# A change to a kernel

A Trainium2 kernel in raw Bass. Each change is traced through the code before it is run; then its result is given, and at the end why.

## The kernel

This version passes the check below. Parts that the changes do not touch are left out, as marked.

~~~python
from contextlib import ExitStack
import concourse.bass as bass
from concourse import mybir
F32 = mybir.dt.float32
F16 = mybir.dt.float16
BF16 = mybir.dt.bfloat16
ALU = mybir.AluOpType
ACT = mybir.ActivationFunctionType
AX = mybir.AxisListType
P = 128
BATCH, TOK, DM, CTX_TOK, CTX_DIM = 16, 256, 256, 120, 128
LANES = 3
SETS = 2
HEADS = 16
NT = TOK // P
KT = DM // P
EPS = 1e-5
EXPERTS, TOP_EXPERTS, TOP_DIM, TOP_K = 8, 16, 64, 4
HID = 1024
NEG = -1.0e30
LOW, MARK = -3.0e38, 3.0e38
RING = 3
PBUF = 4
PBUF32 = 2
MBUF = 4
# ... lines 26 to 32 stand in the diff
EXACT_LAG = 2
PV_LAG = 4
class Attn:
    def __init__(self, name, dim, keys, scale, causal=False, keep_after=False, splat=False):
        self.name, self.dim, self.keys, self.scale = name, dim, keys, scale
        self.causal, self.keep_after, self.splat = causal, keep_after, splat
        self.tiles = HEADS * dim // P
# ... lines 40 to 53 left out
class Counts:
    def __init__(self):
        self.increments, self.awaited = {}, {}
    def one(self, sem):
        self.increments[sem.num] = self.increments.get(sem.num, 0) + 1
        return 1
    def sent(self, sem):
        return self.increments.get(sem.num, 0)
    def upcoming(self, engine, sem, n=1):
        key = (str(engine.engine), sem.num)
        self.awaited[key] = self.awaited.get(key, 0) + n
        return self.awaited[key]
# ... lines 66 to 73 left out
def phase_order():
    phases, at, started = [], {}, 0
    for lane in LANE_ORDER:
        k, b = at.get(lane, (len(ATTNS), None))
# ... lines 78 to 80 left out
        at[lane] = k + 1, b
    return phases
LANE = {b: lane for _, b, lane in phase_order()}
PHASES = [(k, b) for k, b, _ in phase_order()]
PHASE = {kb: p for p, kb in enumerate(PHASES)}
NEXT = {b: min((n for n in LANE if n > b and LANE[n] == LANE[b]), default=None) for b in LANE}
ORDER = [(k, b, h) for k, b in PHASES for h in heads_of(ATTNS[k])]
STEPS = len(ORDER) + PV_LAG
TAIL = len(ATTNS)
def low_on_pool(g):
    return g % PAIR == 1 and not ATTNS[ORDER[g][0]].keep_after
def ends_group(a, h):
    return h % a.group == a.group - 1 or h == HEADS - 1
CHAINS = [(k, b) for k in range(TAIL + 1) for b in range(BATCH)]
TURNS = 4
TURNS_OF_PHASE = HEADS // PAIR * TURNS
# ... lines 97 to 112 left out
def places(k, b):
    if k > 0:
        first = PHASE[k - 1, b] + 1
        for stage, at in EARLY[k]:
            yield stage, first * TURNS_OF_PHASE + at
    last = PHASE[k, b] - 1 if k < TAIL else first + 1
    late = LATE_SOON[k] if k > 0 and last == first else LATE.get(k, LATE_OTHER)
    for stage, at in late:
        yield stage, last * TURNS_OF_PHASE + at
PLACE = {(chain, stage): at for chain in CHAINS for stage, at in places(*chain)}
FIRST_CHAIN = (0, PHASES[0][1])
def has_stage(engine, stage):
    if stage in VECTOR_ONLY:
        return engine == "vector"
    return stage != "ctx" or engine in ("vector", "gpsimd")
def timetable(engine):
    table = {}
    for (chain, stage), at in sorted(PLACE.items(), key=lambda item: (item[1], item[0][0][0])):
        if chain != FIRST_CHAIN and has_stage(engine, stage):
            table.setdefault(at, []).append(chain)
    return table
TIMETABLE = {engine: timetable(engine) for engine in ENGINES}
def turn(engine, between, n, m):
    for chain in TIMETABLE[engine].get(n // PAIR * TURNS + m, ()):
        next(between[chain])
def finish(engine, between):
    for at in sorted(TIMETABLE[engine]):
        if at >= STEPS // PAIR * TURNS:
            for chain in TIMETABLE[engine][at]:
                next(between[chain])
def z_of(k, b):
    return (PHASE[k - 1, b] + 1) % 2
def decoder(nc, io, out):
    with ExitStack() as ctx:
        def sb(name, shape, dt=F32):
            return ctx.enter_context(nc.sbuf_tensor(name, shape, dt))
        def semaphore(name):
            return ctx.enter_context(nc.semaphore(name))
        def pair(name, tiles, n, partitions=P):
            return sb(name, [partitions, 2, tiles, n], F16)
        w_qkv0 = pair("w_qkv0", KT, 3 * DM)
# ... lines 154 to 158 left out
        w_exp = pair("w_exp", EXPERTS * KT, DM)
# ... lines 160 to 186 left out
        ident_h = sb("ident_h", [P, P], F16)
# ... lines 188 to 199 left out
        x = [sb(f"x{s}", [P, NT, DM]) for s in range(LANES)]
        xa = [sb(f"xa{s}", [P, NT, DM]) for s in range(LANES)]
        z = [sb(f"z{s}", [P, NT, DM]) for s in range(2)]
        cx = [sb(f"cx{s}", [P, CTX_DIM]) for s in range(LANES)]
        cxT = [t[:, 0:CTX_TOK] for t in cx]
# ... lines 205 to 216 left out
        xT, yT, xoT = inT[:, :, 0:KT, :], inT[:, :, KT:2 * KT, :], oT[:, :, 0:KT, :]
# ... lines 218 to 243 left out
        staged = [semaphore(f"staged{b}") for b in range(STAGING)]
        high_made = semaphore("high_made")
        low_made = semaphore("low_made")
        s_const = semaphore("s_const")
        a_full, v_full, o_full = semaphore("a_full"), semaphore("v_full"), semaphore("o_full")
        a_done, v_done, o_done = semaphore("a_done"), semaphore("v_done"), semaphore("o_done")
        x_in = [semaphore(f"x{s}_in") for s in range(LANES)]
        c_in = [semaphore(f"c{s}_in") for s in range(LANES)]
# ... lines 252 to 257 left out
        z_ready = [semaphore(f"z_ready{s}") for s in range(LANES)]
# ... lines 259 to 268 left out
        out_done = [semaphore(f"out{s}_done") for s in range(2)]
        counts = Counts()
        one, sent, upcoming, bank_of = counts.one, counts.sent, counts.upcoming, counts.bank_of
        def load(e, i, dst, src):
            e.dma_start(dst, src).then_inc(w_ready[i], 16)
            w_count[i] += 16
        def rows(ap, kt):
# ... lines 276 to 286 stand in the diff
            step_t, step_n = max(1, 512 // n), min(n, 512)
            for t in range(0, tiles, step_t):
                nt = min(step_t, tiles - t)
# ... lines 290 to 295 stand in the diff
        for n in range(EXPERTS):
            add_weight(w_exp, io["expert_w"][n], n * KT)
        for w, name in ((w_qkv2, "qkv2"), (w_o2, "o2")):
            add_weight(w, io[name])
        for a in range(2):
            for w, name in ((w_aq, f"wq{a}"), (w_ak, f"wk{a}"), (w_av, f"wv{a}"), (w_li1, f"li1_{a}"),
                            (w_li2, f"li2_{a}"), (w_li3, f"li3_{a}")):
# ... lines 303 to 311 stand in the diff
                load(e, 0, dlt[:, 1], io["deltas_t"].rearrange("(t p) d -> p t d", p=P))
                load(e, 0, s_small[:, 0:2], io["log_scales"])
                load(e, 0, s_small[:, 2:4], io["log_amps"])
                load(e, 0, s_small[:, 4:5], spread_row(io["movement"]))
                load(e, 0, s_small[:, 5:6], spread_row(io["temperature"]))
                load(e, 0, p32[0:EXPERTS, 1, 0:DM], io["expert_b"])
                load(e, 1, r_router[:, :], spread_row(io["router_b"]))
                load(e, 1, bq2[:, :], io["bqkv2"])
                for r, name in enumerate(("bo2", "li1_b0", "li1_b1", "li3_b0", "li3_b1")):
                    load(e, 0, p32[BROW + r:BROW + r + 1, 0, 0:DM], io[name].rearrange("(a n) -> a n", a=1))
                load(e, 1, r_route[:, :], spread_row(io["route"]))
                for a in range(2):
                    for dst, src in ((gx, "lnx_g"), (bx, "lnx_b"), (gy, "lny_g"), (by, "lny_b"),
                                     (g3, "ln3_g"), (b3, "ln3_b"), (b_li2, "li2_b")):
                        load(e, 1, dst[a][:, :], io[f"{src}{a}"])
# ... lines 327 to 336 stand in the diff
            def _(e):
                g = nc.gpsimd
                made = [0]
                def step(instruction):
                    made[0] += 1
                    instruction.then_inc(s_const, 1)
                    e.wait_ge(s_const, made[0])
                for t in (ident, ident_h, mask_k, mask_q):
# ... lines 345 to 347 left out
                for t in (ident, ident_h):
# ... lines 349 to 372 left out
                step(g.memset(pv[:, :, :], -1.0))
                step(g.memset(gm[:, :, :], 0.0))
            n_const = len("ident ident_h mask_k mask_q".split()) + 4 + 2 + 6
            s_act = semaphore("s_act")
            s_dv = semaphore("s_dv")
            @block.scalar
            def _(e):
# ... lines 380 to 389 stand in the diff
                made = [0]
                def step(instruction):
                    made[0] += 1
                    instruction.then_inc(s_dv, 1)
                    e.wait_ge(s_dv, made[0])
                e.wait_ge(s_const, n_const)
                e.wait_ge(w_ready[0], w_count[0])
# ... lines 397 to 399 left out
                step(v.tensor_tensor(s_small[:, 6:8], s_small[:, 6:8], s_small[:, 6:8], ALU.mult))
                step(v.tensor_scalar(s_small[:, 6:8], s_small[:, 6:8], 1e-8, None, ALU.add))
                step(v.reciprocal(s_small[:, 6:8], s_small[:, 6:8]))
                step(v.tensor_scalar(inv_var[:, :], s_small[:, 6:8], -0.5, None, ALU.mult))
                step(v.tensor_scalar(s_small[:, 10:11], s_small[:, 10:11], 1.0, None, ALU.add))
                step(v.reciprocal(s_small[:, 10:11], s_small[:, 10:11]))
                step(v.tensor_scalar(dlt[:, :, :, :], dlt[:, :, :, :], s_small[:, 10:11], 0.2, ALU.mult, ALU.mult))
                step(v.tensor_tensor(cen[:, :, :, :], cen[:, :, :, :], dlt[:, :, :, :], ALU.add))
                step(v.tensor_tensor(dlt[:, 0], cen[:, 0], cen[:, 0], ALU.mult))
                step(v.tensor_reduce(w_bias[:, :], dlt[:, 0], AX.X, ALU.add))
                step(v.tensor_tensor(w_bias[:, :], w_bias[:, :], inv_var[:, :], ALU.mult))
                step(v.tensor_scalar(s_small[:, 5:6], s_small[:, 5:6], 0.1, 10.0, ALU.max, ALU.min))
                step(v.reciprocal(s_small[:, 5:6], s_small[:, 5:6]))
                step(v.tensor_scalar(s_small[:, 8:10], s_small[:, 8:10], s_small[:, 5:6], None, ALU.mult))
                for o in range(2):
                    step(v.tensor_reduce(parity[:, o:o + 1], block16[:, o::2, 0], AX.X, ALU.add))
                    step(v.tensor_scalar(k_scale[:, o], s_small[:, 8:10], parity[:, o:o + 1], None, ALU.mult))
                step(v.tensor_scalar(cen[:, 1], cen[:, 1], -2.0, None, ALU.mult))
                for t in range(KT):
                    step(v.tensor_tensor(minus2c[:, t].rearrange("p (h s) -> p h s", s=16), block16[:, :, :],
                                         cen[:, 1, t:t + 1, :].broadcast_to([P, 8, 16]), ALU.mult))
                step(v.tensor_scalar(b_rows[:, 0, :], p32[BROW:BROW + 5, 0, 0:DM], W_SCALE, None, ALU.mult))
                step(v.scalar_tensor_tensor(b_rows[:, 1, :], p32[BROW:BROW + 5, 0, 0:DM], W_SCALE, b_rows[:, 0, :],
                                            ALU.mult, ALU.subtract))
                step(v.tensor_scalar(g_rows[:, 0, :], p32[GROW:GROW + 2, 0, :], W_SCALE, None, ALU.mult))
                step(v.scalar_tensor_tensor(g_rows[:, 1, :], p32[GROW:GROW + 2, 0, :], W_SCALE, g_rows[:, 0, :],
                                            ALU.mult, ALU.subtract))
# ... lines 427 to 437 stand in the diff
                return freed[what]
            def was_split(*what):
                return ready[what]
            def has_high(*what):
                return high.get(what, freed[what])
            def low_made_of(g):
                on_pool = low_on_pool(g)
                return pp_ready if on_pool else ps_ready, sum(low_on_pool(m) == on_pool for m in range(g + 1))
            def loads_of(b):
                return sum(LANE[n] == LANE[b] for n in range(b + 1))
# ... lines 448 to 450 left out
            def _(e):
                mm = nc.tensor.matmul
# ... lines 453 to 471 left out
                def product_of_banks(o, stationary, moving, halves, start):
                    for half, split_half in enumerate(halves):
                        if split_half is not None:
                            e.wait_ge(*was_split(*split_half))
                        for n in (2 * half, 2 * half + 1):
                            for a_, b_ in PARTS:
                                last = mm(o, stationary(a_, n), moving(b_, n), start=start and (n, a_, b_) == (0, 0, 0),
                                          stop=half == 1 and n == 3 and (a_, b_) == PARTS[-1])
                    return last
                def product(o, stationary, moving, n_in, more=False, start=True, low=None, x_moves=True):
                    highs = [(n, a_, b_) for n in range(n_in) for a_, b_ in ((0, 0), (1, 0) if x_moves else (0, 1))]
                    lows = [(n, 0, 1) if x_moves else (n, 1, 0) for n in range(n_in)]
                    for n, a_, b_ in highs:
                        mm(o, stationary(a_, n), moving(b_, n), start=start and (n, a_, b_) == (0, 0, 0), stop=False)
                    if low is not None:
                        e.wait_ge(*was_split(*low))
                    for n, a_, b_ in lows:
                        last = mm(o, stationary(a_, n), moving(b_, n), start=False, stop=n == n_in - 1 and not more)
                    return last
                def stream(ps, times):
                    for _ in range(times):
                        mm(ps[:, :], ident_h[:, :], w_exp[:, 0, 0:2, :].rearrange("p t n -> p (t n)"),
                           start=True, stop=True)
                def transposes(src, n_feat, *what, first=0, by="dve", after=None, meanwhile=0):
                    ps = slot("a", *what, by=by)
                    if after is not None:
                        stream(ps, meanwhile)
                        e.wait_ge(*after)
                    for f in range(n_feat):
                        for t in range(NT):
                            c = (first + f) * P
                            last = nc.tensor.transpose(ps[:, f * TOK + t * P:f * TOK + t * P + P],
                                                       src[:, t, c:c + P], ident[:, :])
                    last.then_inc(a_full, one(a_full))
                def to_xT(src, normed, *what, by="dve"):
                    if by == "act":
# ... lines 508 to 514 stand in the diff
                            ready[(*what, 0)] = ready[what]
                            times["split"] += 1
                            ready[what] = ready[(*what, 2)] = split_done, times["split"]
                    for m in range(0, tiles, 2):
                        ps = slot("a", *what, by=by)
                        freed[(*what, m)] = freed[what]
                        for i in range(2):
                            c = col + (m + i) * P
                            last = product(ps[:, i * TOK:i * TOK + n_tok],
                                           lambda wp, n: ws[:, wp, n, c:c + P],
                                           lambda xp, n: src[:, xp, n, 0:n_tok], n_in,
# ... lines 526 to 531 stand in the diff
                        if bias is not None:
                            for part in range(2):
                                mm(o, ident_h[BROW:BROW + 5, BROW + bias:BROW + bias + 1].broadcast_to([5, n]), b_rows[:, part, :],
                                   start=part == 0, stop=False)
                        if halves is not None:
                            last = product_of_banks(o, lambda xp, m: src[:, xp, m, t0:t0 + n],
                                                    lambda wp, m: ws[:, wp, k0 + m, col:col + cols],
                                                    halves if i == 0 else (None, None), bias is None)
                            continue
                        last = product(o, lambda xp, m: src[:, xp, m, t0:t0 + n],
                                       lambda wp, m: ws[:, wp, k0 + m, col:col + cols], n_in,
                                       start=bias is None, low=low if i == 0 else None, x_moves=False)
# ... lines 544 to 546 left out
                def values(a, ws, col, src, n_in, *what):
                    if a.dim == 16:
                        token_major(ws, col, 256, src, n_in, a.key_tiles, "a", *what, by="dve")
                    else:
                        for tile in a.key_tiles:
                            token_major(ws, col, 512, src, n_in, [tile], "a", *what, by="dve")
                def row_scores(pair):
# ... lines 554 to 560 left out
                    for i in range(NT):
                        n = P if a.causal and i == 0 else a.keys
                        for g, ps in zip(pair, banks):
                            t, q0, kx = a.at(ORDER[g][2])
                            last = mm(ps[:, i * TOK:i * TOK + n], qT[s][q0:q0 + 32, 0, t, i * P:i * P + P],
# ... lines 566 to 568 left out
                    if a.causal:
                        for ps in banks:
                            for c in (0, P):
                                mm(ps[:, c:c + P], ident_h[:, :], mask_q[:, c:c + P], start=False, stop=False)
                            mm(ps[:, TOK + P:2 * TOK], ident_h[:, :], mask_q[:, 0:P], start=False, stop=True
                               ).then_inc(v_full, one(v_full))
                def exact_scores(pair):
                    k, b, _ = ORDER[pair[0]]
                    a, s = ATTNS[k], PHASE[k, b] % SETS
                    banks = [slot("a", "p", g) for g in pair]
                    e.wait_ge(*moved("max", pair[-1]))
                    for j, (k0, n) in enumerate(a.key_tiles):
                        i0 = j * P if a.causal else 0
                        for kp, qp in PARTS:
                            for g, ps in zip(pair, banks):
                                t, q0, kx = a.at(ORDER[g][2])
                                mm(ps[0:n, j * TOK:j * TOK + TOK - i0], kT[s][q0:q0 + 32, kp, kx, k0:k0 + n],
# ... lines 586 to 588 left out
                    for g, ps in zip(pair, banks):
                        h = ORDER[g][2]
                        rows = ps[0:n, :].rearrange("p (j c) -> p j c", j=NT)
                        if a.causal:
                            blocks = rows[:, :, 0:P]
                            mm(blocks, ident_h[:, :], mask_k[:, :].rearrange("p (a n) -> p a n", a=1
                                                                             ).broadcast_to([P, NT, P]),
                               start=False, stop=False)
                        for i in range(NT):
# ... lines 598 to 602 left out
                            moving = ident_h[:, :]
# ... lines 604 to 607 left out
                            last = mm(o, negm[:, h * NT + i:h * NT + i + 1].broadcast_to([P, n]), moving,
                                      start=False, stop=i == NT - 1)
                        last.then_inc(a_full, one(a_full))
                def weighted_values(g):
# ... lines 612 to 624 left out
                    for i in range(NT):
                        c = i * TOK + (h % a.group) * (D + 1)
                        o = o_bank[group % 2][:, c:c + D + 1]
                        if a.keep_after:
                            for part in range(2):
                                mm(o, pr(part, P, i * P), zero_one[:, :], start=part == 0, stop=False)
                            if i == 0:
                                for pp, vp in PARTS:
                                    mm(o, pr(pp, P, TOK), val[s][:, vp, HEADS + h, :], start=False, stop=False)
                            else:
                                for part in range(2):
                                    mm(o, pr(part, P, TOK + P), zero_one[:, :], start=False, stop=False)
                            for pp, vp in PARTS:
                                last = mm(o_bank[group % 2][:, c:c + D], probm[:, pp, g % MBUF, i, :],
# ... lines 639 to 642 left out
                        for j in js:
                            n = a.key_tiles[j][1]
                            c1 = j * TOK + i * P - (j * P if a.causal else 0)
                            for pp, vp in PARTS:
                                last = mm(o, pr(pp, n, c1), val[s][0:n, vp, j * HEADS + h, 32 - D:33],
# ... lines 648 to 652 left out
                def gates_transposed(chosen, k, b):
# ... lines 654 to 656 left out
                    for part in range(2):
                        for t in range(NT):
                            c = part * TOK + t * P
                            last = mm(ps[0:16, c:c + P], gm_parts[:, part, t, :], ident_h[:, :],
                                      start=True, stop=True)
                    last.then_inc(a_full, one(a_full))
                def gain_rows(i):
                    ps = slot("v", "gain")
                    for part in range(2):
                        last = mm(ps[:, :], ident_h[GROW:GROW + 2, GROW + i:GROW + i + 1].broadcast_to([2, P]),
                                  g_rows[:, part, :], start=part == 0, stop=part == 1)
                    last.then_inc(v_full, one(v_full))
                def hidden_layer(w1, w2, name, k, b, xT, hidT, bias=None, gates=None, low=None):
                    for part in range(2):
# ... lines 671 to 675 left out
                        if gates is not None:
                            for m in range(part * 4, part * 4 + 4, 2):
                                ps = slot("v", "mix")
                                for i in range(2):
                                    for p_ in range(2):
                                        last = mm(ps[:, i * TOK:(i + 1) * TOK], gates[:, m + i, :], gmT[:, p_, :],
# ... lines 682 to 689 left out
                def between_attentions(k, b):
# ... lines 691 to 710 left out
                    if k == 2:
# ... lines 712 to 717 left out
                        for n in range(EXPERTS):
                            if n in (1, 4):
                                yield
                            if n == 1:
                                e.wait_ge(*moved("gmT", k, b))
# ... lines 723 to 740 left out
                    if k == 5:
# ... lines 742 to 748 left out
                        e.wait_ge(*moved("gmT", k, b))
# ... lines 750 to 752 left out
                    if k == 0:
                        e.wait_ge(x_in[s], 16 * loads_of(b))
# ... lines 755 to 811 left out
            def _(e):
# ... lines 813 to 826 left out
                def to_features(ps, high, at, gain=None, offset=None):
# ... lines 828 to 831 left out
                    for f in range(KT):
                        for dst in (high[:, 0, f, :], raw[:, at + f, :]):
                            last = act(dst, src[:, f, :], ACT.Identity, bias=offset[:, f:f + 1],
                                       scale=1.0 if gain is None else gain[:, f:f + 1])
# ... lines 836 to 862 left out
                def value_tiles(a, s):
                    cols = HEADS * a.dim
# ... lines 865 to 869 left out
                def exponentials(g):
# ... lines 871 to 876 left out
                    cols = TOK * len(a.key_tiles) - (P if a.causal else 0)
                    act(p32[0:n, g % PBUF32, 0:cols], ps[0:n, 0:cols], ACT.Exp, bias=p_log[0:n, :], scale=a.scale)
                    act(prob[0:n, 0, g % PBUF, 0:cols], ps[0:n, 0:cols], ACT.Exp, bias=p_log[0:n, :],
                        scale=a.scale).then_inc(a_done, one(a_done))
                def hidden_layer(k, name, function, bias=None):
                    for part in range(2):
                        at = next_half()
                        for m in range(0, 4, 2):
                            e.wait_ge(a_full, upcoming(e, a_full))
                            ps = ring_a[bank_of(e, a_full)]
                            if bias is None:
                                last = act(raw[:, at + m:at + m + 2, :], ps[:, :].rearrange("p (t n) -> p t n", t=2),
                                           function, scale=1 / W_SCALE)
# ... lines 890 to 897 left out
                def between_attentions(k, b):
# ... lines 899 to 914 left out
                    if k == 2:
# ... lines 916 to 924 left out
                        act(gmT[:, :, :], ring_a[bank_of(e, a_full)][0:16, :].rearrange("p (c n) -> p c n", c=2),
                            ACT.Copy).then_inc(a_done, one(a_done))
# ... lines 927 to 936 left out
                    if k == 5:
# ... lines 938 to 940 left out
                        act(ex[:, :, :], ring_a[bank_of(e, a_full)][:, 0:NT * TOP_EXPERTS].rearrange(
                            "p (t n) -> p t n", t=NT), ACT.Exp, scale=-1 / W_SCALE).then_inc(a_done, one(a_done))
                        yield
                        e.wait_ge(a_full, upcoming(e, a_full))
                        act(gmT[:, :, :], ring_a[bank_of(e, a_full)][0:16, :].rearrange("p (c n) -> p c n", c=2),
                            ACT.Copy).then_inc(a_done, one(a_done))
# ... lines 947 to 952 left out
                    else:
# ... lines 954 to 961 left out
                        if i == 1:
                            e.wait_ge(a_full, upcoming(e, a_full))
                            ps = ring_a[bank_of(e, a_full)]
                            for dst in (yT[:, 0, 0, 0:CTX_TOK], raw[:, at + 2, 0:CTX_TOK]):
                                last = act(dst, ps[:, 0:CTX_TOK], ACT.Identity, bias=by[i][:, 0:1],
                                           scale=gy[i][:, 0:1])
# ... lines 968 to 1009 left out
            def _(e):
# ... lines 1011 to 1027 left out
                def norm_end(number, src, dst, ready=dve_step, n=P, nt=NT):
                    i = (number - 1) % 2
                    e.wait_ge(rstd_ready, number)
                    for t in range(nt):
                        signal = dve_step if t < nt - 1 else ready
                        v.tensor_scalar(dst[0:n, t, :], src[0:n, t, :], mv[i][0:n, t, 0:1], rstd[i][0:n, t:t + 1],
                                        ALU.subtract, ALU.mult).then_inc(signal, one(signal))
                    e.wait_ge(dve_step, sent(dve_step))
                    e.wait_ge(ready, sent(ready))
                def gain(s):
                    e.wait_ge(v_full, upcoming(e, v_full))
                    rows = ring_v[bank_of(e, v_full)][:, :].rearrange("p (c a n) -> p c a n", c=2, a=1)
                    for c, op, done in ((0, ALU.mult, dve_step), (1, ALU.add, v_done)):
                        v.scalar_tensor_tensor(xa[s][:, :, :], rows[:, c].broadcast_to([P, NT, DM]), 1 / W_SCALE,
                                               xa[s][:, :, :], ALU.mult, op).then_inc(done, one(done))
# ... lines 1043 to 1045 left out
                def split(src, high, low, scale=None):
# ... lines 1047 to 1050 left out
                    v.tensor_scalar(high, src, scale, None, ALU.mult).then_inc(dve_step, one(dve_step))
                    e.wait_ge(dve_step, sent(dve_step))
                    return v.scalar_tensor_tensor(low, src, scale, high, ALU.mult, ALU.subtract)
                def next_half(*what):
                    e.wait_ge(*moved(*what))
# ... lines 1056 to 1099 left out
                def split_values(a, k, b):
                    s = PHASE[k, b] % SETS
                    cols = HEADS * a.dim
# ... lines 1103 to 1117 left out
                def low_exponentials(g):
                    a = ATTNS[ORDER[g][0]]
                    e.wait_ge(*moved("p", g))
                    rows = a.key_tiles[0][1]
                    cols = TOK * len(a.key_tiles) - (P if a.causal else 0)
                    low_part(prob[0:rows, 1, g % PBUF, 0:cols], p32[0:rows, g % PBUF32, 0:cols],
                             prob[0:rows, 0, g % PBUF, 0:cols]).then_inc(ps_ready, one(ps_ready))
# ... lines 1125 to 1140 left out
                def add_bank(dst, other, scale=1 / W_SCALE):
                    e.wait_ge(v_full, upcoming(e, v_full))
                    ps = ring_v[bank_of(e, v_full)][:, :].rearrange("p (t n) -> p t n", t=NT)
                    v.scalar_tensor_tensor(dst[:, :, :], ps, scale, other[:, :, :],
                                           ALU.mult, ALU.add).then_inc(v_done, one(v_done))
                    e.wait_ge(v_done, sent(v_done))
                def hidden_layer(name, k, b, hidT, dst, gated=False):
                    for part in range(2):
# ... lines 1149 to 1152 left out
                        for m in (0, 2):
                            e.wait_ge(*moved(name + str(part), k, b, m))
                            tiles = raw[:, at + m:at + m + 2, :]
# ... lines 1156 to 1165 left out
                def choose_best():
                    e.wait_ge(v_full, upcoming(e, v_full))
                    v.scalar_tensor_tensor(
# ... lines 1169 to 1171 left out
                        ALU.mult, ALU.add).then_inc(v_done, one(v_done))
# ... lines 1173 to 1177 left out
                    v.tensor_scalar(nmax[:, :], top8[:, :, 0], -1.0, None, ALU.mult).then_inc(nmax_ready, one(nmax_ready))
# ... lines 1179 to 1186 left out
                    for t in range(NT):
                        v.tensor_scalar(gm[:, t, 0:EXPERTS], gm[:, t, 0:EXPERTS], gate[:, t:t + 1],
                                        None, ALU.mult).then_inc(dve_step, one(dve_step))
# ... lines 1190 to 1194 left out
                def choose_four(k, b):
                    e.wait_ge(*moved("sel", k, b))
# ... lines 1197 to 1212 left out
                    v.tensor_scalar(gate[:, :], gate[:, :], r_route[:, 0:1], None, ALU.mult).then_inc(dve_step, one(dve_step))
                    v.scalar_tensor_tensor(gm[:, :, :], mr[:, :, 0:16], 2.0, pe16[:, :, 0:16],
                                           ALU.is_equal, ALU.mult).then_inc(dve_step, one(dve_step))
# ... lines 1216 to 1225 left out
                def between_attentions(k, b):
# ... lines 1227 to 1264 left out
                    if k == 2:
# ... lines 1266 to 1269 left out
                        for n in range(EXPERTS):
# ... lines 1271 to 1276 left out
                            for t in range(NT):
                                signal = dve_step if t < NT - 1 else v_done
                                v.scalar_tensor_tensor(x[s][:, t, :], ps[:, t * DM:(t + 1) * DM],
                                                       gmw[:, t, n:n + 1], x[s][:, t, :],
                                                       ALU.mult, ALU.add).then_inc(signal, one(signal))
# ... lines 1282 to 1287 left out
                    if k == 4:
                        e.wait_ge(c_in[s], 16 * 2 * loads_of(b))
# ... lines 1290 to 1294 left out
                    if k >= 4:
# ... lines 1296 to 1300 left out
                        if k == 4:
                            number = norm_begin(xa[s])
                            yield
                            norm_end(number, xa[s], xa[s])
                            gain(s)
                            number = norm_begin(xa[s])
                            yield
                            norm_end(number, xa[s], zk, z_ready[s])
                            yield
                        else:
                            v.tensor_tensor(flat(zk), flat(x[s]), flat(xa[s]), ALU.add).then_inc(x_free, one(x_free))
# ... lines 1312 to 1332 left out
                    if k == 1:
                        e.wait_ge(c_in[s], 16 * (2 * loads_of(b) - 1))
                        split(cxT[s], yT[:, 0, 0, 0:CTX_TOK], yT[:, 1, 0, 0:CTX_TOK]
# ... lines 1336 to 1341 left out
                    else:
                        at = next_half("yT", k, b)
                        low_part(xT[:, 1], raw[:, at:at + KT, :], xT[:, 0]).then_inc(dve_step, one(dve_step))
                        low_part(yT[:, 1, 0, 0:CTX_TOK], raw[:, at + 2, 0:CTX_TOK], yT[:, 0, 0, 0:CTX_TOK]
                                 ).then_inc(split_done, one(split_done))
                    yield
                    for what in ("q", "k"):
                        if a.splat:
                            at = next_half(what + "_raw", k, b)
                            v.tensor_tensor(raw[:, at + KT:at + 2 * KT, :], raw[:, at:at + 2, :],
                                            raw[:, at:at + 2, :], ALU.mult).then_inc(split_done, one(split_done))
# ... lines 1353 to 1361 left out
                for _ in between[FIRST_CHAIN]:
                    pass
                for n in range(0, STEPS, PAIR):
# ... lines 1365 to 1379 left out
            def _(e):
# ... lines 1381 to 1386 left out
                def low_exponentials(m):
                    a = ATTNS[ORDER[m][0]]
                    e.wait_ge(*moved("p", m))
                    n = a.key_tiles[0][1]
                    cols = TOK * len(a.key_tiles) - (P if a.causal else 0)
                    g.tensor_tensor(prob[0:n, 1, m % PBUF, 0:cols], p32[0:n, m % PBUF32, 0:cols],
                                    prob[0:n, 0, m % PBUF, 0:cols], ALU.subtract).then_inc(pp_ready, one(pp_ready))
# ... lines 1394 to 1403 left out
                def between_attentions(k, b):
                    s = LANE[b]
                    if k > 0:
                        yield
                        root()
                        if k >= 4:
                            g.tensor_tensor(xa[s][:, :, :], xa[s][:, :, :], xs,
# ... lines 1411 to 1443 left out
                for _ in between[FIRST_CHAIN]:
                    pass
                for n in range(0, STEPS, PAIR):
                    turn("gpsimd", between, n, 0)
                    for head in (n - EXACT_LAG, n - EXACT_LAG + 1):
                        if 0 <= head < len(ORDER) and low_on_pool(head):
                            low_exponentials(head)
                        if 0 <= head < len(ORDER) and ATTNS[ORDER[head][0]].keep_after:
# ... lines 1452 to 1471 stand in the diff
                    fetch(cx[LANE[b]][0:CTX_TOK, :], io["ctx"][b], c_in[LANE[b]])
                def send(b):
# ... lines 1474 to 1484 stand in the diff
                        fetch_x(following, b)
                    if (k, stage) == (TAIL, "r3"):
                        send(b)
                    if (k, stage) == (1, "xT"):
                        fetch_ctx(b)
                    if (k, stage) == (4, "xT") and following is not None:
                        fetch_ctx_t(following, b)
                for s in range(2):
                    e.wait_ge(out_done[s], 16 * sum(z_of(TAIL, b) == s for b in range(BATCH)))
def laid_out(i):
# ... lines 1495 to 1500 left out
    d = {
        "x": np_("x"),
        "ctx": np_("ctx_512"),
        "ctx_t": np_("ctx_512").transpose(0, 2, 1),
# ... lines 1505 to 1530 left out
    for a in range(2):
        pre = f"L1_xattn_a{a + 1}_"
# ... lines 1533 to 1536 left out
        for w in ("li1", "li2", "li3"):
            d[f"{w}_{a}"] = np_(f"{pre}{w}_w")
# ... lines 1539 to 1545 left out
    return {k: np.ascontiguousarray(v) for k, v in d.items()}
def kernel(**inputs):
# ... lines 1548 to 1551 left out
    data = laid_out(inputs)
    arrays = {f"in_{name}": a for name, a in data.items()}
    io = {name: nc.dram_tensor(f"in_{name}", a.shape, _mybir.dt.from_np(a.dtype), kind="ExternalInput").ap()
          for name, a in data.items()}
    out = nc.dram_tensor("out_0", (BATCH, TOK, DM), _mybir.dt.float32, kind="ExternalOutput").ap()
    decoder(nc, io, out)
    r = _run(nc, [arrays], core_ids=[0])
    return r.results[0]["out_0"]
~~~

## The check

Each version is built for the chip and then run in the instruction-level simulator with its race detector on. The run must end, and the outputs must be finite and agree with the reference within bounds. A version can fail by a data race, a semaphore race, a deadlock, NaN or inf, wrong values, a read of memory that it has not written, or a refusal by the build. The simulator fills memory that was never written with NaN and refuses most reads of bytes that still belong to an earlier tile. The race detector takes semaphore waits and drains, with what follows from them, as order. Queue order serves between TensorE's matmuls and transposes, except in the row-tile case below; on another engine it does not order a compute instruction's write after an earlier compute instruction's read, whatever the distance. It also counts as data races, when nothing orders them, two engines on one PSUM bank and 32-partition quadrant, reads included; two matmuls from different row tiles of one tiling mode into one bank and quadrant; and two Pool instructions in which different Q7 cores both read or both write the same 16 partitions, the cores being counted from each operand's start partition. A wait on an engine's compute instruction covers its earlier compute instructions. Most reads of SBUF or PSUM bytes last written under another tensor's name are refused, padding included.

## Change 1, to the kernel above

~~~diff
--- before.py
+++ after.py
@@ -26,7 +26,8 @@
 W_SCALE = 64.0
 P_LOG = 4.1588830833596715
 PARTS = ((0, 0), (1, 0), (0, 1))
-STAGING = 8
+STAGING = 5
+AT_ONCE = 4
 PAIR = 2
 BROW, GROW = 32, 64
 STREAM_NORM, STREAM_GATES, STREAM_HEADS, STREAM_ROWS = 0, 0, 0, 2
@@ -276,11 +277,11 @@
             return ap.rearrange("(t p) n -> p t n", p=P) if kt > 1 else ap
         def spread_row(ap):
             return ap.rearrange("(a n) -> a n", a=1).broadcast_to([P, ap.shape[0]])
-        buffers = x + xa + z
+        buffers = xa + z
         def staging(n, tiles, cols):
             flat = buffers[n % STAGING][:, :, :].rearrange("p a b -> p (a b)")
             return flat[:, 0:tiles * cols].rearrange("p (a b) -> p a b", b=cols)
-        chunks = []
+        chunks, made_with = [], {}
         def add_weight(w, src, first=0):
             tiles, n = src.shape[0] // P, src.shape[1]
             view = src.rearrange("(t p) n -> p t n", p=P)
@@ -290,6 +291,7 @@
                 for c in range(0, n, step_n):
                     m = min(step_n, n - c)
                     chunks.append((w[:, :, first + t:first + t + nt, c:c + m], view[:, t:t + nt, c:c + m], nt, m))
+            made_with[w.name] = len(chunks)
         for w, name in ((w_qkv0, "qkv0"), (w_o0, "o0"), (w_q1, "q1"), (w_kv1, "kv1"), (w_o1, "o1"),
                         (w_router, "router")):
             add_weight(w, io[name])
@@ -303,9 +305,41 @@
                 add_weight(w[a], io[name])
         for w, name in ((w_sel, "sel"), (w_keys, "keys"), (w_vals, "values")):
             add_weight(w, io[name])
+        def fetch_weights(e, n):
+            _, src, tiles, cols = chunks[n]
+            if n >= STAGING:
+                e.wait_ge(low_made, n + 1 - STAGING)
+            e.dma_start(staging(n, tiles, cols), src).then_inc(staged[n % STAGING], 16)
+        def weights_high(e, n):
+            parts, _, tiles, cols = chunks[n]
+            e.wait_ge(staged[n % STAGING], 16 * (n // STAGING + 1))
+            nc.scalar.activation(parts[:, 0], staging(n, tiles, cols), ACT.Copy, scale=W_SCALE
+                                 ).then_inc(high_made, 1)
+        def weights_on_pool(e, n):
+            parts, _, tiles, cols = chunks[n]
+            e.wait_ge(staged[n % STAGING], 16 * (n // STAGING + 1))
+            nc.gpsimd.tensor_scalar(parts[:, 0], staging(n, tiles, cols), W_SCALE, None, ALU.mult)
+            nc.gpsimd.tensor_scalar(staging(n, tiles, cols), staging(n, tiles, cols), W_SCALE, None, ALU.mult
+                                    ).then_inc(high_made, 1)
+            e.wait_ge(high_made, n + 1)
+            nc.gpsimd.tensor_tensor(parts[:, 1], staging(n, tiles, cols), parts[:, 0], ALU.subtract
+                                    ).then_inc(low_made, 1)
+        def weights_low(e, n):
+            parts, _, tiles, cols = chunks[n]
+            e.wait_ge(staged[n % STAGING], 16 * (n // STAGING + 1))
+            e.wait_ge(high_made, n + 1)
+            nc.vector.scalar_tensor_tensor(parts[:, 1], staging(n, tiles, cols), W_SCALE, parts[:, 0],
+                                           ALU.mult, ALU.subtract).then_inc(low_made, 1)
+        def rows_of(t, b):
+            return t[b].rearrange("(t p) f -> p t f", p=P)
+        def later_chunk(step):
+            n = AT_ONCE + step // PAIR
+            return range(n, min(n + 1, len(chunks)))
         with nc.Block() as block:
             @block.sync
             def _(e):
+                for n in range(AT_ONCE):
+                    fetch_weights(e, n)
                 load(e, 0, cen[:, 0], io["centers"].rearrange("(t p) d -> p t d", p=P))
                 load(e, 0, cen[:, 1], io["centers_t"].rearrange("(t p) d -> p t d", p=P))
                 load(e, 0, dlt[:, 0], io["deltas"].rearrange("(t p) d -> p t d", p=P))
@@ -327,10 +361,10 @@
                     for c, name in enumerate(("ln_g", "ln_b")):
                         load(e, 0, p32[GROW + a:GROW + a + 1, 0, c * DM:(c + 1) * DM],
                              io[f"{name}{a}"].rearrange("(a n) -> a n", a=1))
-                for n, (_, src, tiles, cols) in enumerate(chunks):
-                    if n >= STAGING:
-                        e.wait_ge(low_made, n + 1 - STAGING)
-                    e.dma_start(staging(n, tiles, cols), src).then_inc(staged[n % STAGING], 16)
+                for b in range(LANES):
+                    e.dma_start(x[LANE[b]][:, :, :], rows_of(io["x"], b)).then_inc(x_in[LANE[b]], 16)
+                for b in range(LANES):
+                    e.dma_start(cxT[LANE[b]], io["ctx_t"][b]).then_inc(c_in[LANE[b]], 16)
                 e.wait_ge(w_ready[0], w_count[0])
                 e.wait_ge(w_ready[1], w_count[1])
             @block.gpsimd
@@ -380,10 +414,8 @@
                 e.wait_ge(w_ready[0], w_count[0])
                 nc.scalar.activation(s_small[:, 6:10], s_small[:, 0:4], ACT.Exp).then_inc(s_act, 1)
                 nc.scalar.activation(s_small[:, 10:11], s_small[:, 4:5], ACT.Exp, scale=-1.0).then_inc(s_act, 1)
-                for n, (parts, _, tiles, cols) in enumerate(chunks):
-                    e.wait_ge(staged[n % STAGING], 16 * (n // STAGING + 1))
-                    nc.scalar.activation(parts[:, 0], staging(n, tiles, cols), ACT.Copy, scale=W_SCALE
-                                         ).then_inc(high_made, 1)
+                for n in range(AT_ONCE):
+                    weights_high(e, n)
             @block.vector
             def _(e):
                 v = nc.vector
@@ -427,11 +459,8 @@
                 step(v.tensor_scalar(b_exp[:, 0, :], p32[0:EXPERTS, 1, 0:DM], W_SCALE, None, ALU.mult))
                 step(v.scalar_tensor_tensor(b_exp[:, 1, :], p32[0:EXPERTS, 1, 0:DM], W_SCALE, b_exp[:, 0, :],
                                             ALU.mult, ALU.subtract))
-                for n, (parts, _, tiles, cols) in enumerate(chunks):
-                    e.wait_ge(staged[n % STAGING], 16 * (n // STAGING + 1))
-                    e.wait_ge(high_made, n + 1)
-                    v.scalar_tensor_tensor(parts[:, 1], staging(n, tiles, cols), W_SCALE, parts[:, 0],
-                                           ALU.mult, ALU.subtract).then_inc(low_made, 1)
+                for n in range(AT_ONCE):
+                    weights_low(e, n)
         with nc.Block() as block:
             freed, ready, raw_order, low_banks, high = {}, {}, [], [], {}
             def moved(*what):
@@ -508,7 +537,13 @@
                         to_raw(*what)
                     after = None if normed is None else (normed, upcoming(e, normed))
                     transposes(src, KT, *what, by=by, after=after, meanwhile=STREAM_NORM)
+                waited = [AT_ONCE]
+                def weights_made(ws):
+                    if made_with.get(ws.name, 0) > waited[0]:
+                        waited[0] = made_with[ws.name]
+                        e.wait_ge(low_made, waited[0])
                 def feature_major(ws, col, tiles, src, n_in, n_tok, *what, by="act", low=None):
+                    weights_made(ws)
                     if by == "act":
                         to_raw(*what)
                         if tiles == 4:
@@ -526,6 +561,7 @@
                                            low=low if (m, i) == (0, 0) else None)
                         last.then_inc(a_full, one(a_full))
                 def token_major(ws, col, cols, src, n_in, tiles, which, *what, k0=0, bias=None, by="act", low=None, halves=None):
+                    weights_made(ws)
                     ps = slot(which, *what, by=by)
                     for i, (t0, n) in enumerate(tiles):
                         o = ps[0:n, i * cols:(i + 1) * cols]
@@ -1452,20 +1488,18 @@
                             masked_exponentials(head)
                     for m in range(1, TURNS):
                         turn("gpsimd", between, n, m)
+                    for w in later_chunk(n):
+                        weights_on_pool(e, w)
                 finish("gpsimd", between)
             @block.sync
             def _(e):
                 def fetch(dst, src, sem):
                     e.dma_start(dst, src).then_inc(sem, 16)
-                def rows_of(t, b):
-                    return t[b].rearrange("(t p) f -> p t f", p=P)
-                def fetch_x(b, last=None):
-                    if last is not None:
-                        e.wait_ge(*moved("x", last))
+                def fetch_x(b, last):
+                    e.wait_ge(*moved("x", last))
                     fetch(x[LANE[b]][:, :, :], rows_of(io["x"], b), x_in[LANE[b]])
-                def fetch_ctx_t(b, last=None):
-                    if last is not None:
-                        e.wait_ge(*moved("yT", 4, last))
+                def fetch_ctx_t(b, last):
+                    e.wait_ge(*moved("yT", 4, last))
                     fetch(cxT[LANE[b]], io["ctx_t"][b], c_in[LANE[b]])
                 def fetch_ctx(b):
                     e.wait_ge(*was_split("xT", 1, b))
@@ -1474,11 +1508,11 @@
                     e.wait_ge(*moved("out", b))
                     s = z_of(TAIL, b)
                     e.dma_start(rows_of(out, b), z[s][:, :, :]).then_inc(out_done[s], 16)
-                for b in range(LANES):
-                    fetch_x(b)
-                for b in range(LANES):
-                    fetch_ctx_t(b)
-                for (chain, stage), _ in sorted(PLACE.items(), key=lambda item: item[1]):
+                fetched = AT_ONCE
+                for (chain, stage), at in sorted(PLACE.items(), key=lambda item: item[1]):
+                    while fetched < len(chunks) and (fetched - STAGING - AT_ONCE + 1) * TURNS <= at:
+                        fetch_weights(e, fetched)
+                        fetched += 1
                     k, b = chain
                     following = NEXT[b]
                     if (k, stage) == (TAIL, "h2") and following is not None:
~~~

### Trace

1. Hunks in order.
 - Constants: `STAGING` goes from 8 to 5, and `AT_ONCE = 4` is new.
 - `buffers = xa + z` drops the three `x` tiles. `made_with` maps a weight's name to its chunk count.
 - New helpers: `fetch_weights`, `weights_high`, `weights_on_pool`, `weights_low`, `later_chunk`. They touch staging tiles, weight pairs, `staged[]`, `high_made` and `low_made`.
 - Sync, first block: fetches 4 chunks, then the constants, then the first `x` and `ctx_t` loads.
 - Scalar and vector, first block: 4 chunks instead of all.
 - TensorE: `weights_made` waits on `low_made` in `feature_major` and `token_major`.
 - Pool main loop: `weights_on_pool` once per pair. Sync main loop: later fetches, and the first loads are removed.

2. Slots. There are 3 `xa` and 2 `z` tiles, so 5 buffers match `STAGING = 5`. Each holds 2 x 256 = 512 fp32 columns, and a chunk has at most 512 columns. Chunks 0 to 3 take xa0, xa1, xa2, z0. Chunk 4 takes z1, chunk 5 takes xa0. The sizes agree.

3. Is the first block complete without the rest? `w_qkv0` is 256 x 768: `step_t = 1`, `step_n = 512`, so 2 x 2 = 4 chunks. `AT_ONCE = 4` covers exactly `w_qkv0`, and `waited = [4]` makes its later lookup skip the wait. The scalar waits `staged[n] >= 16`, and the vector waits `high_made >= n + 1`. The end of the block orders them before the second block.

4. Moved loads. `x` no longer serves as staging, so its load needs no wait on weights. Each of 3 lanes gets one +16 on `x_in` and one on `c_in`. The reader's `16 * loads_of(b)` gives 16, and `16 * (2 * loads_of(b) - 1)` gives 16. The unused-`last` branches of `fetch_x` and `fetch_ctx_t` disappear along with the unconditional calls, so no wait is lost.

5. Semaphore values in the second block. Chunk 4: `staged[4] >= 16`. Chunk 5: its fetch waits `low_made >= 1`, then `staged[0] >= 32`. Chunk 8: `low_made >= 4`, already met after block one. Chunk 9: due at `at >= 4`, waits `low_made >= 5`, which Pool supplies at the end of pair 0. Pool raises `high_made` to 5 for chunk 4 and waits for `n + 1 = 5`. One producer at a time raises each counter, so no increment can substitute for another. The values are consistent.

6. Could TensorE and Pool wait in a circle? `w_o0` is chunk 4, made at pair 0; `w_q1` and `w_kv1` follow at pairs 1 and 2; `w_o1` and the router by pair 4; experts 9 to 16 at pairs 5 to 12. A phase has 8 pairs, and weights after `w_qkv0` serve later stages of the chains. The stage tables are left out, so an exact margin cannot be formed; the printed lines show no circle.

7. The new Pool body, chunk 4, z1:
 `nc.gpsimd.tensor_scalar(parts[:, 0], staging(n, tiles, cols), W_SCALE, None, ALU.mult)` reads z1.
 `nc.gpsimd.tensor_scalar(staging(n, tiles, cols), staging(n, tiles, cols), W_SCALE, None, ALU.mult).then_inc(high_made, 1)` overwrites z1.
 Does anything make the second one's write follow the first one's read? The first carries no `then_inc`, and no `wait_ge` or drain stands between the two calls. The next line, `e.wait_ge(high_made, n + 1)`, comes after the overwrite; it covers both instructions only for the third.

8. Could Pool's order close it? Both run on the same partitions, so each core works on its own share, and the Trainium skill's GPSIMD page says completion gates whoever waits on the semaphore and does not hold back the next Pool instruction. The stated check takes waits and drains as order and says that, outside TensorE, queue order does not order a write after an earlier read. This is exactly that pair: read of z1, then write of z1, on Pool. It remains open at chunk 4 and recurs for every later chunk. It does not depend on a left-out line, since both instructions are adjacent inside one printed function.

9. The third instruction subtracts `parts[:, 0]` from the scaled staging after the wait, so its reads after writes are covered. Operands are SBUF on Pool, which is legal; there is no PSUM operand. The refetch of z1, chunk 9, waits for `low_made >= 5`, so it follows the last read.

10. Staging against the main use of `xa` and `z`. The printed uses of `zk` and of Pool's `xa[s]` lie under `k >= 4`, later than the conversion if phases interleave the lanes. `phase_order` and the earlier norms are partly left out, so this stays undecided.

11. `stream` reads `w_exp[:, 0, 0:2, :]` as moving operand with no `weights_made`. Before the change all of `w_exp` was written in block one; now expert 0 is chunk 9, written at pair 5. Do any calls with a nonzero count run earlier? `STREAM_NORM` is 0, but `STREAM_ROWS` is 2, and its call is on left-out lines. If it runs in the first pairs, TensorE reads unwritten bytes. The call site is not visible, so this ranks second.

12. Weighing. Slots, counters and moved loads agree. The certain fault is the unordered in-place overwrite of the staging tile in `weights_on_pool`, present on every schedule from chunk 4. The `w_exp` read could surface as an unwritten read if an early `stream` call exists. The forecast is a data race on the staging tile between two neighbouring Pool instructions.

Verdict before the run: it fails with a data race (chance of passing: 10 in 100).

### Result

The version read memory that it had not written, or went out of bounds.

~~~text
RuntimeError: Attempt to read data for sbuf tensor w_exp (id: 12) accessed memory that's uninitialized
~~~

## Trying a fix

Step 11 found it: the message's `w_exp` is the moving operand of `stream`, now converted from chunk 9 on. Likely an early `STREAM_ROWS` call reads it; `w_qkv0` is ready after block one. Steps 7 and 8 name a second fault, Pool's unordered overwrite, which two counted increments mend.

~~~diff
--- before.py
+++ after.py
@@ -319,8 +319,10 @@
             parts, _, tiles, cols = chunks[n]
             e.wait_ge(staged[n % STAGING], 16 * (n // STAGING + 1))
-            nc.gpsimd.tensor_scalar(parts[:, 0], staging(n, tiles, cols), W_SCALE, None, ALU.mult)
+            nc.gpsimd.tensor_scalar(parts[:, 0], staging(n, tiles, cols), W_SCALE, None, ALU.mult
+                                    ).then_inc(high_made, 1)
+            e.wait_ge(high_made, 2 * n - AT_ONCE + 1)
             nc.gpsimd.tensor_scalar(staging(n, tiles, cols), staging(n, tiles, cols), W_SCALE, None, ALU.mult
                                     ).then_inc(high_made, 1)
-            e.wait_ge(high_made, n + 1)
+            e.wait_ge(high_made, 2 * n - AT_ONCE + 2)
             nc.gpsimd.tensor_tensor(parts[:, 1], staging(n, tiles, cols), parts[:, 0], ALU.subtract
                                     ).then_inc(low_made, 1)
@@ -520,5 +522,5 @@
                 def stream(ps, times):
                     for _ in range(times):
-                        mm(ps[:, :], ident_h[:, :], w_exp[:, 0, 0:2, :].rearrange("p t n -> p (t n)"),
+                        mm(ps[:, :], ident_h[:, :], w_qkv0[:, 0, 0, 0:2 * DM],
                            start=True, stop=True)
                 def transposes(src, n_feat, *what, first=0, by="dve", after=None, meanwhile=0):
~~~

The first block writes all of `w_qkv0`, and its slice has the same 512 fp16 columns, so `stream` reads only written bytes. Pool's counts run 5 and 6 for chunk 4, then 7 and 8 for chunk 5; `weights_low` waits only for counts up to 4. The main remaining risk is an early use of `xa` or `z` on left-out lines, while those tiles still stage weights. The printed uses lie at `k >= 4`, which favours a pass. Chance of passing: 77 in 100.

The patched version passed the check.

The run confirms the two edits together (the patched version was not run on a chip). Reading `w_qkv0` cures the read. The Pool wait adds more order than the fault needed: "a second fault" is shown by no run, nor was that hunk tested alone. It gives up a core's freedom to start the overwrite before the other cores have finished reading. That an early `STREAM_ROWS` call exists is a guess at left-out lines.

## Why change 1 failed

The deciding rule, that unwritten memory may as a rule not be read, is the stated check's. Before the change every weight chunk was converted in the first block, whose end protected the read in `stream`. `weights_made` now guards `feature_major` and `token_major`, while `stream` calls `mm` directly. A chip would likely lose nothing: the patched version's outputs stay right with unrelated weights as the operand, so the product is discarded. The new operand then mends what the check refuses, and probably no output on a chip. A chip was not run.

The trace in hindsight. Step 11 found the read but left it second because the call is unseen. The printed `STREAM_ROWS` of 2, with the other three `STREAM_` constants 0, pointed to a call with the row scores, which begin with the first pairs.

Steps 8 and 12 took the pair of Pool instructions in `weights_on_pool` for a race, and step 12 called it certain; what step 7 says of the lines is true. The first run's message does not report a race there, and the patched version orders the pair, so neither run settles it. Step 8 also cut short its page: a core starts the next instruction "as soon as it finishes its share". Both instructions span the same 128 partitions from start 0, so each core finishes reading its share before it overwrites it. The stated check's rule on a write after a read makes no exception for this, so the forecast had a ground, but not a certainty. A simulator pass settles nothing for a chip.

Step 1 says that `made_with` maps a weight's name to its chunk count. It stores `len(chunks)`, the running total up to and including that weight, which is what the wait on `low_made` needs.

Steps 6 and 11 put expert 0 at exactly chunk 9, pair 5, and the text before the patch repeats chunk 9. The shapes of `o0`, `q1`, `kv1`, `o1` and the router are not printed; 9 is only the least possible.

To carry over. When a change delays the writing of a weight and adds a wait in the helpers that use it, list every other read of that tensor, filler matmuls included, and check that each one follows the write.
